# A change to a kernel

A Trainium2 kernel in Tile for eight cores. Each change is traced through the code before it is run; then its result is given, and at the end why.

## The inputs

From the reference program:

~~~python
kernel_name = 'mk_hybrid_d1_jaxref_r8_f1d7cb'
~~~

The reference program's inputs, by name, type and shape, before any split over the cores:

~~~text
L0_attn_a_hidden_states: bfloat16 [1, 2048, 256]
L0_attn_a_Wq: bfloat16 [256, 384]
L0_attn_a_Wk: bfloat16 [256, 384]
L0_attn_a_Wv: bfloat16 [256, 384]
L0_attn_a_Wa: bfloat16 [256, 6]
L0_attn_a_Wb: bfloat16 [256, 6]
L0_attn_a_Wg: bfloat16 [256, 384]
L0_attn_a_Wo: bfloat16 [384, 256]
L0_attn_a_conv_q: bfloat16 [384, 4]
L0_attn_a_conv_k: bfloat16 [384, 4]
L0_attn_a_conv_v: bfloat16 [384, 4]
L0_attn_a_rms_w: bfloat16 [64]
L0_attn_b_Wq: bfloat16 [256, 256]
L0_attn_b_Wkv: bfloat16 [256, 64]
L0_attn_b_Wk: bfloat16 [64, 256]
L0_attn_b_Wv: bfloat16 [64, 256]
L0_attn_b_Wo: bfloat16 [256, 256]
L0_ffn_gate_up_proj: bfloat16 [8, 352, 256]
L0_ffn_down_proj: bfloat16 [8, 256, 176]
L0_ffn_router_w: bfloat16 [8, 256]
~~~

## The kernel

This version passes the check below.

~~~python
import math
import ml_dtypes
import numpy as np
import concourse.bass as bass
from concourse import mybir
BF = mybir.dt.bfloat16
F32 = mybir.dt.float32
ALU = mybir.AluOpType
ACTF = mybir.ActivationFunctionType
ALL = ("core_a", "core_b", "hbm")
NC8 = [list(range(8))]
A, B, FF = "L0_attn_a_", "L0_attn_b_", "L0_ffn_"
NWARM = 19
MAGIC = 1.5 * 2.0**23
EPS = 1e-5
def input_shard_spec():
    return {
        A + "hidden_states": (None, ALL, None),
        FF + "gate_up_proj": (ALL, None, None),
        FF + "down_proj": (None, ALL, None),
    }
def _tables():
    bf = ml_dtypes.bfloat16
    p = np.arange(128)
    cb = np.zeros((128, 128 + 128 + 128 + 272 + 512), np.float32)
    cb[:, 0:128] = np.eye(128)
    cb[:, 128:256] = (p[:, None] // 32 == p[None, :] // 32)
    cb[:, 256:384] = (p[:, None] // 16 == p[None, :] // 16)
    vb = np.zeros((128, 2, 8, 17))
    vb[p[:, None], :, (p // 16)[:, None], :] = 1.0
    cb[:, 384:656] = vb.reshape(128, 272)
    k = p[:, None]
    q = p[None, :]
    Bm = (q >= k).astype(np.float32)
    Am = (k > q).astype(np.float32)
    cb[:, 656:1168] = np.concatenate([Bm, Bm, Am, Am], 1)
    cf = np.zeros((128, 20), np.float32)
    invf = 1.0 / 10000.0 ** (np.arange(0, 64, 2) / 64.0)
    ip = invf[p % 32] / (2 * math.pi)
    cf[:, 0] = -ip
    cf[:, 1] = ip
    cf[:, 2] = 0.5
    cf[:, 3] = 0.5
    cf[:, 4] = -0.5
    cf[:, 5] = math.pi / 2
    cf[:, 6] = (p // 16) % 2 == 0
    cf[:, 7] = (p // 16) % 2 == 1
    cf[:, 8:16] = -2e-6 * np.arange(8)
    cf[:, 16] = EPS
    cf[:, 17] = MAGIC
    pc = np.zeros((8, 128, 1 + 32 + 32), np.float32)
    for r in range(8):
        pc[r, :, 0] = float(r > 0)
        na = np.array([1.0 if c >= r else 0.0 for c in range(8)])
        pc[r, :, 1:33] = np.tile(na, 4)
        pc[r, :, 33:65] = np.tile(1 - na, 4)
    pm = np.zeros((8, 128, 256), np.float32)
    for r in range(8):
        if r > 0:
            pm[r] = 1.0
        else:
            pm[r, :, 128:256] = (k % 16) <= q
    return cb.astype(bf), cf, pc.reshape(8 * 128, 65), pm.astype(bf).reshape(8 * 128, 256)
def kernel(tc, ins, outs, stage=4):
    nc = tc.nc
    out = outs[0]
    cbn, cfn, pcn, pmn = _tables()
    cb_d, cf_d = nc.inline_tensor(cbn, name="tab_bf"), nc.inline_tensor(cfn, name="tab_f")
    pc_d, pm_d = nc.inline_tensor(pcn, name="tab_core"), nc.inline_tensor(pmn, name="tab_mask")
    hs = ins[A + "hidden_states"]
    V, S, G, T = nc.vector, nc.scalar, nc.gpsimd, nc.tensor
    TO = (1, 0)
    with tc.sbuf_pool(name="w", bufs=1) as W, tc.psum_pool(name="ps", bufs=1) as PS:
        def sb(name, shape, dt=BF, **kw):
            return W.tile(shape, dt, name=name, **kw)
        def big(name, shape, dt=F32):
            return PS.tile(shape, dt, name=name, tag="big", bufs=2, padded_shape=None)
        rg = [sb("rg%d" % t, [128, 8, 256]) for t in range(2)]
        rc = sb("rc", [96, 8, 6], F32)
        guT = sb("guT", [128, 8, 2, 352])
        dnT = sb("dnT", [128, 8, 11, 32])
        rl1 = sb("rl1", [64, 8, 128])
        rxh = sb("rxh", [4, 8, 256])
        rlp = sb("rlp", [64, 8, 16])
        rfl = sb("rfl", [128, 8, 2], F32)
        cnt = sb("cnt", [128, 2], F32)
        def ld(eng, name, shape, src, dt=BF):
            t = sb(name, shape, dt)
            eng.dma_start(out=t[:], in_=src)
            return t
        wz = sb("wz", [128, 256])
        V.memset(wz[:], 1.0)
        def tset(n, after=None):
            name = {6: "natural_log_exp_and_others", 18: "silu_and_others"}[n]
            if after is None:
                S.preload_act_table_set(name)
            else:
                with tc.issue_after(after.ins):
                    S.preload_act_table_set(name)
        def warm(n, src=None, tag="y"):
            src = wz[:] if src is None else src
            kk = src.shape[0]
            pw = PS.tile([128, 256], F32, name="pw", tag=tag, bufs=2)
            for _ in range(n):
                T.matmul(pw[:], wz[0:kk, 0:128], src, start=True, stop=True)
        x0a = sb("x0a", [128, 2, 256])
        x0 = [x0a[:, t, :] for t in range(2)]
        SY = nc.sync
        wab_n = sb("wabn", [128, 2, 2, 6])
        cv = sb("cv", [96, 2, 4, 4])
        SY.dma_start(out=x0a[:], in_=hs[0].rearrange("(t p) d -> p t d", p=128))
        cf = ld(S, "cf", [128, 20], cf_d[:, :], F32)
        tset(6)
        SY.dma_start(out=wab_n[:, 0], in_=ins[A + "Wa"].rearrange("(k p) n -> p k n", p=128))
        SY.dma_start(out=wab_n[:, 1], in_=ins[A + "Wb"].rearrange("(k p) n -> p k n", p=128))
        cba = ld(SY, "cba", [128, 384], cb_d[:, 0:384])
        SY.dma_start(out=cv[:, :, 1, :], in_=ins[A + "conv_k"].rearrange("(th p e) j -> e p th j", p=96, e=2)[0])
        SY.dma_start(out=cv[:, :, 0, :], in_=ins[A + "conv_q"].rearrange("(th p e) j -> e p th j", p=96, e=2)[0])
        wk = ld(SY, "wk", [128, 2, 384], ins[A + "Wk"].rearrange("(k p) n -> p k n", p=128))
        wq = ld(SY, "wq", [128, 2, 384], ins[A + "Wq"].rearrange("(k p) n -> p k n", p=128))
        SY.dma_start(out=cv[:, :, 2:4, :], in_=ins[A + "conv_v"].rearrange("(th p e) j -> p th e j", p=96, e=2))
        wv = ld(SY, "wv", [128, 2, 384], ins[A + "Wv"].rearrange("(k p) n -> p k n", p=128))
        spid = nc.sync.partition_id()
        pc = ld(SY, "pc", [128, 65], pc_d[bass.ds(spid * 128, 128), :], F32)
        gun = ld(SY, "gun", [88, 4, 256], ins[FF + "gate_up_proj"][0].rearrange("(a p) d -> p a d", p=88))
        wg = ld(SY, "wg", [128, 2, 384], ins[A + "Wg"].rearrange("(k p) n -> p k n", p=128))
        dwn = ld(SY, "dwn", [32, 8, 176], ins[FF + "down_proj"].rearrange("e d h -> d e h"))
        rwn = ld(SY, "rwn", [8, 256], ins[FF + "router_w"][:, :])
        wo = ld(SY, "wo", [96, 2, 2, 256], ins[A + "Wo"].rearrange("(th p e) n -> p th e n", p=96, e=2))
        rw = sb("rw", [96, 2])
        for hh in range(3):
            SY.dma_start(out=rw[hh * 32:(hh + 1) * 32, :], in_=ins[A + "rms_w"].rearrange("(p e) -> p e", e=2))
        bwq = ld(SY, "bwq", [128, 2, 256], ins[B + "Wq"].rearrange("(k p) n -> p k n", p=128))
        bwkv = ld(SY, "bwkv", [128, 2, 64], ins[B + "Wkv"].rearrange("(k p) n -> p k n", p=128))
        cbb_ = ld(SY, "cbb_", [128, 784], cb_d[:, 384:1168])
        bwk = ld(SY, "bwk", [64, 256], ins[B + "Wk"][:, :])
        bwv = ld(SY, "bwv", [64, 256], ins[B + "Wv"][:, :])
        pm = ld(SY, "pm", [128, 256], pm_d[bass.ds(spid * 128, 128), :])
        bwo = ld(SY, "bwo", [128, 2, 256], ins[B + "Wo"].rearrange("(k p) n -> p k n", p=128))
        ident = cba[:, 0:128]
        ones96 = cba[0:96, 128:224]
        bd16 = cba[:, 256:384].rearrange("p (h n) -> p h n", h=8)
        bdv = cbb_[:, 0:272].rearrange("p (d h n) -> p d h n", d=2, h=8)
        amask = cbb_[:, 272:784]
        neghalf, halfpi, epsc, magic = cf[:, 4:5], cf[:, 5:6], cf[:, 16:17], cf[:, 17:18]
        flag = pc[:, 0:1]
        with tc.collective(replica_groups=NC8, shared_outs=[rg[0][:], rg[1][:], rc[:], guT[:], dnT[:], rl1[:], rlp[:], rxh[:], rfl[:]], sems=9) as cc:
            def gather(i, dst, src, dflat, sflat):
                inc = cc.remote_dma_broadcast_einops(dflat, sflat, remote_sem=cc.sems[i], repeat="R p f -> S p R f")
                cc.wait_inc(cc.sems[i], inc, acquire=[dst])
            lastact = [None]
            def rstd_act(mv, rs, n=128):
                S.activation(out=rs, in_=mv, func=ACTF.Ln, bias=epsc[0:n, :])
                lastact[0] = S.activation(out=rs, in_=rs, func=ACTF.Exp, scale=-0.5)
                return lastact[0]
            def rstd_pool(mv, rs):
                G.tensor_scalar(out=rs, in0=mv, scalar1=EPS, scalar2=None, op0=ALU.add)
                G.tensor_tensor(out=rs, in0=rs, in1=neghalf, op=ALU.pow)
            def ln_tile(x, tag, how, evac):
                st, mv, rs = sb("st" + tag, [128, 6], F32), sb("mv" + tag, [128, 2], F32), sb("rs" + tag, [128, 1], F32)
                V.bn_stats(out=st[:], in_=x)
                V.bn_aggr(out=mv[:], in_=st[:])
                (rstd_act if how == "act" else rstd_pool)(mv[:, 1:2], rs[:])
                hn = sb("hn" + tag, [128, 256])
                V.tensor_scalar(out=hn[:], in0=x, scalar1=mv[:, 0:1], scalar2=rs[:], op0=ALU.subtract, op1=ALU.mult)
                pt = PS.tile([128, 2, 128], BF, name="pt" + tag, tag="m", bufs=2)
                for k in range(2):
                    T.transpose(pt[:, k, :], hn[:, k * 128:(k + 1) * 128], ident)
                xt = sb("xt" + tag, [128, 2, 128])
                if evac == "act":
                    S.copy(out=xt[:], in_=pt[:])
                else:
                    V.tensor_copy(xt[:], pt[:])
                return xt
            ET = mybir.EngineType
            x1 = [None, None]
            with tc.manual_schedule(engines={ET.PE, ET.DVE, ET.Activation, ET.Pool}):
                ppid = nc.gpsimd.partition_id()
                bc2 = lambda a: a[:].unsqueeze(1).broadcast_to([96, 2, 256])
                sc = sb("sc", [96, 2, 4, 4], F32)
                D = [sb("D%d" % i, [96, 2, 2, 4, 96]) for i in range(2)]
                def dscale(eng, lo):
                    eng.tensor_tensor(out=sc[:, :, lo:lo + 2, :], in0=cv[:, :, lo:lo + 2, :], in1=cf[0:96, lo:lo + 2].unsqueeze(1).unsqueeze(3).broadcast_to([96, 2, 2, 4]), op=ALU.mult)
                def diag(eng, i, th, s):
                    eng.tensor_tensor(out=D[i][:, th, s], in0=ident[0:96, 0:96].unsqueeze(1).broadcast_to([96, 4, 96]),
                                      in1=sc[:, th, 2 * i + s, :].unsqueeze(2).broadcast_to([96, 4, 96]), op=ALU.mult)
                warm(NWARM)
                wab = sb("wab", [128, 2, 2, 6, 32])
                G.tensor_copy(wab[:].rearrange("p a k h r -> p (a k h) r"), wab_n[:].rearrange("p a k h -> p (a k h)").unsqueeze(2).broadcast_to([128, 24, 32]))
                mv3, rs3 = sb("mv3", [128, 2, 2], F32), sb("rs3", [128, 2], F32)
                for i in range(2):
                    st = sb("sta%d" % i, [128, 6], F32)
                    V.bn_stats(out=st[:], in_=x0[i])
                    V.bn_aggr(out=mv3[:, i, :], in_=st[:])
                rstd_act(mv3[:, :, 1], rs3[:])
                tset(18)
                hn = [sb("hna%d" % i, [128, 256]) for i in range(2)]
                xto, xth = sb("xto", [128, 2, 256]), sb("xth", [128, 2, 4])
                for i in (1, 0):
                    V.tensor_scalar(out=hn[i][:], in0=x0[i], scalar1=mv3[:, i, 0:1], scalar2=rs3[:, i:i + 1], op0=ALU.subtract, op1=ALU.mult)
                gather(7, rxh[:], hn[1][124:128, :], rxh[:], hn[1][124:128, :])
                pt = [PS.tile([128, 2, 128], BF, name="pta%d" % i, tag="m", bufs=2) for i in range(2)]
                for i in (1, 0):
                    for k in range(2):
                        T.transpose(pt[i][:, k, :], hn[i][:, k * 128:(k + 1) * 128], ident)
                    V.tensor_copy(xto[:, :, i * 128:(i + 1) * 128], pt[i][:])
                tA, alpha, tB = sb("tA", [96, 2, 256], F32), sb("alpha", [96, 2, 256], F32), sb("tB", [96, 2, 256])
                for ab in range(2):
                    pl = PS.tile([96, 2, 256], F32, name="pl%d" % ab, tag="y", bufs=2)
                    for th in range(2):
                        for k in range(2):
                            T.matmul(pl[:, th, :], wab[:, ab, k, 3 * th:3 * th + 3, :].rearrange("p h r -> p (h r)"), xto[:, k, :], start=(k == 0), stop=(k == 1))
                    S.activation(out=(tA if ab == 0 else tB)[:], in_=pl[:], func=ACTF.Tanh, scale=0.5)
                dscale(V, 0)
                diag(V, 0, 0, 1)
                diag(V, 0, 0, 0)
                xhs = sb("xhs", [4, 256])
                G.tensor_copy(xhs[:], rxh[:, bass.ds((ppid + 7) % 8, 1), :].rearrange("p a b -> p (a b)"))
                G.tensor_scalar(out=alpha[:], in0=tA[:], scalar1=0.5, scalar2=0.5, op0=ALU.mult, op1=ALU.add)
                dscale(G, 2)
                for th in range(2):
                    for s in range(2):
                        diag(G, 1, th, s)
                ysb, pps = [None] * 4, [None] * 4
                def proj(s, w, eo):
                    pps[s] = PS.tile([96, 2, 512], F32, name="proj%d" % s, tag="big", bufs=2)
                    for th in range(2):
                        for k in range(2):
                            T.matmul(pps[s][:, th, 4:260], w[:, k, th * 192 + eo:(th + 1) * 192:2], xto[:, k, :], start=(k == 0), stop=(k == 1))
                def projh(s, w, eo, eng):
                    for th in range(2):
                        for k in range(2):
                            T.matmul(pps[s][:, th, 0:4], w[:, k, th * 192 + eo:(th + 1) * 192:2], xth[:, k, :], start=(k == 0), stop=(k == 1), skip_group_check=True)
                    y = sb("y%d" % s, [96, 2, 260])
                    if eng == "act":
                        S.copy(out=y[:], in_=pps[s][:, :, 0:260])
                    else:
                        V.tensor_copy(y[:], pps[s][:, :, 0:260])
                    ysb[s] = y
                proj(1, wk, 0)
                proj(0, wq, 0)
                pth = PS.tile([128, 2, 4], BF, name="pth", tag="m", bufs=2)
                for k in range(2):
                    T.transpose(pth[:, k, :], xhs[:, k * 128:(k + 1) * 128], ident[0:4, 0:4])
                V.tensor_scalar(out=xth[:], in0=pth[:], scalar1=flag, scalar2=None, op0=ALU.mult)
                projh(1, wk, 0, "act")
                projh(0, wq, 0, "dve")
                diag(V, 0, 1, 1)
                diag(V, 0, 1, 0)
                Pc = sb("Pc", [96, 2, 256])
                for th in range(2):
                    V.tensor_tensor_scan(out=Pc[:, th, :], data0=alpha[:, th, :], data1=alpha[:, th, :], initial=pc[0:96, 0:1], op0=ALU.mult, op1=ALU.bypass)
                Sx = sb("Sx", [96, 6], F32)
                wos, rwf = sb("wos", [96, 2, 2, 256]), sb("rwf", [96, 2], F32)
                G.tensor_copy(rwf[:], rw[:])
                for e in range(2):
                    G.tensor_scalar(out=wos[:, :, e, :], in0=wo[:, :, e, :], scalar1=rwf[:, e:e + 1], scalar2=None, op0=ALU.mult)
                G.tensor_copy(Sx[:, 4:6], Pc[:, :, 255])
                proj(2, wv, 0)
                projh(2, wv, 0, "act")
                sn, cs, loc, pu, pv, rr, nf, fa = ([None, None] for _ in range(8))
                vb, p1, p2, wr, sg, pg = ([None, None] for _ in range(6))
                gT, dT, rwT = sb("gT", [128, 2, 352]), sb("dT", [128, 11, 32]), sb("rwT", [128, 2, 8])
                pgt = [None, None]
                def delta_mm(th):
                    pu[th] = PS.tile([96, 256], F32, name="pu%d" % th, tag="y", bufs=2)
                    for n, i in enumerate((1, 0)):
                        for j in range(4):
                            T.matmul(pu[th][:], D[0][:, th, i, j, :], ysb[i][:, th, 1 + j:257 + j], start=(n == 0 and j == 0), stop=(n == 1 and j == 3))
                def v_mm(th):
                    pv[th] = PS.tile([96, 2, 256], F32, name="pv%d" % th, tag="m", bufs=2)
                    for e in range(2):
                        for j in range(4):
                            T.matmul(pv[th][:, e, :], D[1][:, th, e, j, :], ysb[2 + e][:, th, 1 + j:257 + j], start=(j == 0), stop=(j == 3))
                def g_mm(th):
                    pg[th] = PS.tile([96, 2, 256], F32, name="pg%d" % th, tag="y", bufs=2)
                    for e in range(2):
                        for k in range(2):
                            T.matmul(pg[th][:, e, :], wg[:, k, th * 192 + e:(th + 1) * 192:2], xto[:, k, :], start=(k == 0), stop=(k == 1))
                def gun_mm(k):
                    pgt[k] = PS.tile([128, 352], BF, name="pgt%d" % k, tag="m", bufs=2)
                    for a in range(4):
                        T.transpose(pgt[k][:, a * 88:(a + 1) * 88], gun[:, a, k * 128:(k + 1) * 128], ident[0:88, 0:88])
                def f_rr(th):
                    rr[th], nf[th], fa[th] = (sb("%s%d" % (n, th), [96, 256], F32) for n in ("rr", "nf", "fa"))
                    S.activation(out=rr[th][:], in_=pu[th][:], func=ACTF.Identity, bias=magic[0:96, :])
                def f_nf(th):
                    V.scalar_tensor_tensor(out=nf[th][:], in0=rr[th][:], scalar=-MAGIC, in1=pu[th][:], op0=ALU.add, op1=ALU.subtract)
                def f_sin(th):
                    sn[th], cs[th] = sb("sn%d" % th, [96, 256]), sb("cs%d" % th, [96, 256])
                    S.activation(out=fa[th][:], in_=nf[th][:], func=ACTF.Abs)
                    S.activation(out=sn[th][:], in_=nf[th][:], func=ACTF.Sin, scale=-6.283185)
                    S.activation(out=cs[th][:], in_=fa[th][:], func=ACTF.Sin, scale=-6.283185, bias=halfpi[0:96, :])
                def f_vb(th):
                    vb[th], p1[th], p2[th], wr[th] = (sb("%s%d" % (n, th), [96, 2, 256]) for n in ("vb", "p1", "p2", "wr"))
                    V.scalar_tensor_tensor(out=vb[th][:], in0=tB[:, th, :].unsqueeze(1).broadcast_to([96, 2, 256]), scalar=1.0, in1=pv[th][:], op0=ALU.add, op1=ALU.mult)
                def f_rot(th):
                    V.tensor_tensor(out=p2[th][:], in0=vb[th][:], in1=bc2(sn[th]), op=ALU.mult)
                    V.tensor_tensor(out=p1[th][:], in0=vb[th][:], in1=bc2(cs[th]), op=ALU.mult)
                    V.tensor_tensor(out=wr[th][:, 0], in0=p1[th][:, 0], in1=p2[th][:, 1], op=ALU.subtract)
                    V.tensor_tensor(out=wr[th][:, 1], in0=p1[th][:, 1], in1=p2[th][:, 0], op=ALU.add)
                def f_scan(th):
                    loc[th] = sb("loc%d" % th, [96, 2, 256])
                    for e in range(2):
                        V.tensor_tensor_scan(out=loc[th][:, e, :], data0=alpha[:, th, :], data1=wr[th][:, e, :], initial=0.0, op0=ALU.mult, op1=ALU.add)
                    V.tensor_copy(Sx[:, 2 * th:2 * th + 2], loc[th][:, :, 255])
                delta_mm(0)
                f_rr(0)
                f_nf(0)
                proj(3, wv, 1)
                projh(3, wv, 1, "act")
                gun_mm(0)
                S.copy(out=gT[:, 0, :], in_=pgt[0][:])
                f_sin(0)
                gun_mm(1)
                S.copy(out=gT[:, 1, :], in_=pgt[1][:])
                v_mm(0)
                f_vb(0)
                delta_mm(1)
                f_rr(1)
                f_rot(0)
                f_nf(1)
                f_sin(1)
                v_mm(1)
                f_vb(1)
                gather(0, guT[:], gT[:], guT[:].rearrange("p r k n -> p r (k n)"), gT[:].rearrange("p k n -> p (k n)"))
                g_mm(0)
                g_mm(1)
                f_scan(0)
                f_rot(1)
                for th in range(2):
                    sg[th] = sb("sg%d" % th, [96, 2, 256])
                    S.activation(out=sg[th][:], in_=pg[th][:], func=ACTF.Silu)
                tset(6)
                dwp = sb("dwp", [32, 11, 8, 16])
                G.tensor_copy(dwp[:], dwn[:].rearrange("d e (t i) -> d t e i", i=16))
                pdt = PS.tile([128, 11, 32], BF, name="pdt", tag="m", bufs=2)
                for t in range(11):
                    T.transpose(pdt[:, t, :], dwp[:, t].rearrange("d e i -> d (e i)"), ident[0:32, 0:32])
                S.copy(out=dT[:], in_=pdt[:])
                prw = PS.tile([128, 2, 8], BF, name="prw", tag="m", bufs=2)
                for k in range(2):
                    T.transpose(prw[:, k, :], rwn[:, k * 128:(k + 1) * 128], ident[0:8, 0:8])
                S.copy(out=rwT[:], in_=prw[:])
                pa = [PS.tile([96, 2, 256], F32, name="pa%d" % th, tag="big", bufs=2) for th in range(2)]
                for e in range(2):
                    T.matmul(pa[0][:, e, :], ident[0:96, 0:96], loc[0][:, e, :], start=(e == 0), stop=False, skip_group_check=True)
                warm(8, loc[0][:, 0, :])
                f_scan(1)
                guP = sb("guP", [128, 2, 2, 11, 8, 16])
                def permute(eng, k, g, i0):
                    n = min(4, 11 - i0)
                    o, i = guP[:, k, g, i0:i0 + n], guT[:, :, k, g * 176 + i0 * 16:g * 176 + (i0 + n) * 16].rearrange("p e (t i) -> p t e i", i=16)
                    if eng is S:
                        S.copy(out=o, in_=i)
                    else:
                        eng.tensor_copy(o, i)
                permute(G, 0, 0, 4)
                permute(G, 1, 0, 4)
                gather(2, rc[:], Sx[:], rc[:], Sx[:])
                gather(1, dnT[:], dT[:], dnT[:].rearrange("p r t d -> p r (t d)"), dT[:].rearrange("p t d -> p (t d)"))
                for e in range(2):
                    T.matmul(pa[1][:, e, :], ident[0:96, 0:96], loc[1][:, e, :], start=(e == 0), stop=False, skip_group_check=True)
                for k, g in ((0, 1), (1, 1)):
                    permute(G, k, g, 4)
                for k, g in ((0, 0), (1, 0), (0, 1), (1, 1)):
                    permute(G, k, g, 8)
                permute(V, 0, 0, 0)
                permute(S, 1, 0, 0)
                permute(V, 0, 1, 0)
                permute(S, 1, 1, 0)
                warm(6, loc[1][:, 0, :])
                ca, cbb, cy = sb("ca", [96, 2, 2, 8], F32), sb("cbb", [96, 4, 8], F32), sb("cy", [96, 4, 8], F32)
                V.tensor_tensor(out=ca[:], in0=rc[:, :, 4:6].rearrange("p c t -> p t c").unsqueeze(2).broadcast_to([96, 2, 2, 8]), in1=pc[0:96, 1:33].rearrange("p (t e c) -> p t e c", e=2, t=2), op=ALU.max)
                V.tensor_tensor(out=cbb[:], in0=rc[:, :, 0:4].rearrange("p c s -> p s c"), in1=pc[0:96, 33:65].rearrange("p (s c) -> p s c", s=4), op=ALU.mult)
                V.tensor_tensor_scan(out=cy[:].rearrange("p s c -> p (s c)"), data0=ca[:].rearrange("p t e c -> p (t e c)"), data1=cbb[:].rearrange("p s c -> p (s c)"), initial=0.0, op0=ALU.mult, op1=ALU.add)
                dg = sb("dg", [96, 4, 96])
                ag, a1, sq, pss, lnr, rms = ([None, None] for _ in range(6))
                for th in range(2):
                    for e in range(2):
                        s = 2 * th + e
                        if s != 1:
                            V.tensor_scalar(out=dg[:, s, :], in0=ident[0:96, 0:96], scalar1=cy[:, s, 7:8], scalar2=None, op0=ALU.mult)
                        else:
                            S.activation(out=dg[:, s, :], in_=ident[0:96, 0:96], func=ACTF.Copy, scale=cy[:, s, 7:8])
                        T.matmul(pa[th][:, e, :], dg[:, s, :], Pc[:, th, :], start=False, stop=(e == 1), skip_group_check=True)
                    sq[th] = sb("sq%d" % th, [96, 2, 256])
                    S.activation(out=sq[th][:], in_=pa[th][:], func=ACTF.Square)
                    pss[th] = PS.tile([96, 256], F32, name="pss%d" % th, tag="m", bufs=2)
                for th in range(2):
                    for e in range(2):
                        T.matmul(pss[th][:], ones96, sq[th][:, e, :], start=(e == 0), stop=(e == 1))
                    lnr[th], rms[th] = sb("lnr%d" % th, [96, 256], F32), sb("rms%d" % th, [96, 256])
                    S.activation(out=lnr[th][:], in_=pss[th][:], func=ACTF.Ln, scale=1.0 / 64, bias=epsc[0:96, :])
                    S.activation(out=rms[th][:], in_=lnr[th][:], func=ACTF.Exp, scale=-0.5)
                for th in range(2):
                    a1[th], ag[th] = sb("a1%d" % th, [96, 2, 256]), sb("ag%d" % th, [96, 2, 256])
                    V.tensor_tensor(out=a1[th][:], in0=pa[th][:], in1=sg[th][:], op=ALU.mult)
                    if th == 1:
                        V.tensor_tensor(out=ag[0][:], in0=a1[0][:], in1=bc2(rms[0]), op=ALU.mult)
                        V.tensor_tensor(out=ag[1][:], in0=a1[1][:], in1=bc2(rms[1]), op=ALU.mult)
                px = [PS.tile([128, 256], F32, name="px%d" % t, tag="y", bufs=2) for t in range(2)]
                for th in range(2):
                    for t in TO:
                        for e in range(2):
                            T.matmul(px[t][:], ag[th][:, e, t * 128:(t + 1) * 128], wos[:, th, e, :], start=(th == 0 and e == 0), stop=(th == 1 and e == 1))
                for t in TO:
                    x1[t] = sb("x1_%d" % t, [128, 256], F32)
                    V.tensor_tensor(out=x1[t][:], in0=px[t][:], in1=x0[t], op=ALU.add)
                warm(10, ag[1][:, 0, :], "m")
            def ffn(xin, t, tag, xt, odt):
                tag = tag + str(t)
                plg = PS.tile([128, 8], F32, name="plg" + tag, tag="m", bufs=2)
                for k in range(2):
                    T.matmul(plg[:], xt[:, k, :], rwT[:, k, :], start=(k == 0), stop=(k == 1))
                lg, mx, bb, th_, mk = (sb(n + tag, [128, w], F32) for n, w in (("lg", 8), ("mx", 8), ("bb", 1), ("th", 8), ("mk", 8)))
                V.tensor_tensor(out=lg[:], in0=plg[:], in1=cf[:, 8:16], op=ALU.add)
                V.max(out=mx[:], in_=lg[:])
                V.scalar_tensor_tensor(out=bb[:], in0=mx[:, 0:1], scalar=mx[:, 1:2], in1=neghalf, op0=ALU.add, op1=ALU.mult)
                S.activation(out=th_[:], in_=lg[:], func=ACTF.Tanh, bias=bb[:])
                V.tensor_scalar(out=mk[:], in0=lg[:], scalar1=mx[:, 1:2], scalar2=None, op0=ALU.is_ge)
                cw = sb("cw" + tag, [128, 8, 16])
                V.scalar_tensor_tensor(out=cw[:], in0=th_[:].unsqueeze(2).broadcast_to([128, 8, 16]), scalar=1.0, in1=mk[:].unsqueeze(2).broadcast_to([128, 8, 16]), op0=ALU.add, op1=ALU.mult)
                pcw = PS.tile([128, 128], BF, name="pcw" + tag, tag="m", bufs=2)
                T.transpose(pcw[:], cw[:].rearrange("p e i -> p (e i)"), ident)
                cwT = sb("cwT" + tag, [128, 128])
                V.tensor_copy(cwT[:], pcw[:])
                py = PS.tile([128, 256], F32, name="py" + tag, tag="y", bufs=2)
                for i0 in (0, 4, 8):
                    n = min(4, 11 - i0)
                    pgu = PS.tile([128, 2, 4, 128], F32, name="pgu%s%d" % (tag, i0), tag="big", bufs=2)
                    for g in range(2):
                        for i in range(n):
                            for k in range(2):
                                T.matmul(pgu[:, g, i, :], guP[:, k, g, i0 + i].rearrange("p e i -> p (e i)"), xt[:, k, :], start=(k == 0), stop=(k == 1))
                    sl, pr, ac = (sb("%s%s%d" % (nm, tag, i0), [128, 4, 128], tag=nm, bufs=3) for nm in ("sl", "pr", "ac"))
                    lastact[0] = S.activation(out=sl[:, 0:n], in_=pgu[:, 0, 0:n], func=ACTF.Silu)
                    V.tensor_tensor(out=pr[:, 0:n], in0=pgu[:, 1, 0:n], in1=sl[:, 0:n], op=ALU.mult)
                    V.tensor_tensor(out=ac[:, 0:n], in0=pr[:, 0:n], in1=cwT[:].unsqueeze(1).broadcast_to([128, n, 128]), op=ALU.mult)
                    for i in range(n):
                        T.matmul(py[:], ac[:, i, :], dnT[:, :, i0 + i, :], start=(i0 + i == 0), stop=(i0 + i == 10))
                xo = sb("xo" + tag, [128, 256], odt)
                V.scalar_tensor_tensor(out=xo[:], in0=py[:], scalar=0.5, in1=xin[:], op0=ALU.mult, op1=ALU.add)
                return xo
            def finish(xs, bfs):
                for t in TO:
                    if not bfs:
                        xb = sb("xb%d" % t, [128, 256])
                        S.copy(out=xb[:], in_=xs[t][:])
                    else:
                        xb = xs[t]
                    gather(3 + t, rg[t][:], xb[:], rg[t][:], xb[:])
                    ov = out[0].rearrange("(r t p) d -> t p r d", r=8, t=2)[t]
                    nc.sync.dma_start(out=ov[:, 0:4], in_=rg[t][:, 0:4])
                    S.dma_start(out=ov[:, 4:8], in_=rg[t][:, 4:8])
            if stage == 1:
                return finish(x1, False)
            xts = {t: ln_tile(x1[t][:], "f%d" % t, "act", "dve") for t in TO}
            tset(18, lastact[0])
            x2 = [None, None]
            for t in TO:
                x2[t] = ffn(x1[t], t, "a", xts[t], F32)
            tset(6, lastact[0])
            if stage == 2:
                return finish(x2, False)
            va = sb("va", [128, 3, 16, 17])
            G.memset(va[:, 1:3, :, 16:17], 1.0)
            G.tensor_copy(va[:, 0, :, 16:17], flag.unsqueeze(1).broadcast_to([128, 16, 1]))
            vP = sb("vP", [128, 2, 8, 17])
            G.tensor_copy(vP[:], bdv)
            lat, qp, kT = [None] * 2, [None] * 2, [None] * 3
            for t in TO:
                xt = ln_tile(x2[t][:], "b%d" % t, "pool" if t == 1 else "act", "act")
                plat = PS.tile([64, 128], F32, name="plat%d" % t, tag="m", bufs=2)
                for k in range(2):
                    T.matmul(plat[:], bwkv[:, k, :], xt[:, k, :], start=(k == 0), stop=(k == 1))
                lat[t] = sb("lat%d" % t, [64, 128])
                V.tensor_copy(lat[t][:], plat[:])
                if t == 1:
                    gather(5, rl1[:], lat[1][:], rl1[:], lat[1][:])
                else:
                    gather(6, rlp[:], lat[0][:, 0:16], rlp[:], lat[0][:, 0:16])
                pq = PS.tile([128, 2, 128], F32, name="pq%d" % t, tag="m", bufs=2)
                for d in range(2):
                    for k in range(2):
                        T.matmul(pq[:, d, :], bwq[:, k, d * 128:(d + 1) * 128], xt[:, k, :], start=(k == 0), stop=(k == 1))
                qp[t] = sb("qp%d" % t, [128, 2, 2, 128])
                S.activation(out=qp[t][:, :, 0, :], in_=pq[:], func=ACTF.Copy, scale=cf[:, 6:7])
                V.tensor_scalar(out=qp[t][:, :, 1, :], in0=pq[:], scalar1=cf[:, 7:8], scalar2=None, op0=ALU.mult)
                def kv(src, b, fl):
                    pk = PS.tile([128, 2, 128], F32, name="pk%d" % b, tag="m", bufs=2)
                    for d in range(2):
                        T.matmul(pk[:, d, :], bwk[:, d * 128:(d + 1) * 128], src, start=True, stop=True)
                    kT[b] = sb("kT%d" % b, [128, 2, 128])
                    V.tensor_copy(kT[b][:], pk[:])
                    pvv = PS.tile([128, 16, 16], F32, name="pvv%d" % b, tag="m", bufs=2)
                    T.matmul(pvv[:].rearrange("p h n -> p (h n)"), src, bwv[:], start=True, stop=True)
                    if fl is None:
                        V.tensor_copy(va[:, b, :, 0:16], pvv[:])
                    else:
                        V.tensor_scalar(out=va[:, b, :, 0:16], in0=pvv[:], scalar1=fl, scalar2=None, op0=ALU.mult)
                kv(lat[t][:], 1 + t, None)
                if t == 1:
                    latH = sb("latH", [64, 128])
                    G.tensor_copy(latH[:], rl1[:, bass.ds((ppid + 7) % 8, 1), :].rearrange("p a b -> p (a b)"))
                    kv(latH[:], 0, flag)
            latP, kP = sb("latP", [64, 8, 16]), sb("kP", [128, 2, 8, 16])
            G.tensor_copy(latP[:], rlp[:, 0, :].unsqueeze(1).broadcast_to([64, 8, 16]))
            pkp = PS.tile([128, 2, 16], F32, name="pkp", tag="m", bufs=2)
            for d in range(2):
                T.matmul(pkp[:, d, :], bwk[:, d * 128:(d + 1) * 128], latP[:, 0, :], start=True, stop=True)
            V.tensor_tensor(out=kP[:], in0=pkp[:].unsqueeze(2).broadcast_to([128, 2, 8, 16]), in1=bd16.unsqueeze(1).broadcast_to([128, 2, 8, 16]), op=ALU.mult)
            pvp = PS.tile([128, 2, 8, 16], F32, name="pvp", tag="m", bufs=2)
            T.matmul(pvp[:].rearrange("p d h n -> p (d h n)"), latP[:].rearrange("p a b -> p (a b)"), bwv[:], start=True, stop=True)
            V.tensor_tensor(out=vP[:, :, :, 0:16], in0=pvp[:], in1=bdv[:, :, :, 0:16], op=ALU.mult)
            eP = sb("eP", [128, 2, 2, 128])
            def persist_scores():
                psp = PS.tile([128, 2, 2, 128], F32, name="psp", tag="m", bufs=2)
                for t in range(2):
                    for d in range(2):
                        for par in range(2):
                            T.matmul(psp[:, t, d, :], kP[:, d].rearrange("p h n -> p (h n)"), qp[t][:, d, par, :], start=(par == 0), stop=(par == 1))
                S.activation(out=eP[:], in_=psp[:], func=ACTF.Exp, scale=0.25)
                V.tensor_tensor(out=eP[:], in0=eP[:], in1=pm[:].rearrange("p (t q) -> p t q", t=2).unsqueeze(2).broadcast_to([128, 2, 2, 128]), op=ALU.mult)
            x3 = [None, None]
            for t in TO:
                po = PS.tile([128, 16, 17], F32, name="po%d" % t, tag="y", bufs=2)
                first = True
                for d in range(2):
                    for jj in range(2):
                        pS = PS.tile([128, 2, 2, 2, 128], F32, name="pS%d%d%d" % (t, d, jj), tag="big", bufs=2)
                        for bi in range(2):
                            for b2 in range(2):
                                j = 2 * jj + b2
                                rows = slice(j * 32, (j + 1) * 32)
                                T.matmul(pS[:, b2, bi], kT[1 + t - bi][rows, d, :], qp[t][rows, d], start=(bi == 0), stop=(bi == 1), tile_position=(j * 32, 0), skip_group_check=True)
                        eS, mS = (sb("%s%d%d%d" % (n, t, d, jj), [128, 2, 2, 2, 128], tag=n, bufs=3) for n in ("eS", "mS"))
                        lastact[0] = S.activation(out=eS[:], in_=pS[:], func=ACTF.Exp, scale=0.25)
                        V.tensor_tensor(out=mS[:].rearrange("p j b a q -> p j (b a q)"), in0=eS[:].rearrange("p j b a q -> p j (b a q)"), in1=amask.unsqueeze(1).broadcast_to([128, 2, 512]), op=ALU.mult)
                        if t == 1 and d == 0 and jj == 1:
                            persist_scores()
                        for b2 in range(2):
                            for par in range(2):
                                h = d * 8 + 4 * jj + 2 * b2 + par
                                for bi in range(2):
                                    T.matmul(po[:, h, :], mS[:, b2, bi, par, :], va[:, 1 + t - bi, h, :], start=first, stop=False, skip_group_check=True)
                                    first = False
                for d in range(2):
                    T.matmul(po[:, d * 8:(d + 1) * 8, :].rearrange("p h n -> p (h n)"), eP[:, t, d, :], vP[:, d].rearrange("p h n -> p (h n)"), start=False, stop=(d == 1), skip_group_check=True)
                okk = sb("okk%d" % t, [128, 16], F32)
                den = sb("den%d" % t, [128, 16], F32)
                V.tensor_copy(den[:], po[:, :, 16])
                V.tensor_scalar(out=okk[:], in0=den[:], scalar1=1e-30, scalar2=None, op0=ALU.is_gt)
                V.scalar_tensor_tensor(out=okk[:], in0=den[:], scalar=1e30, in1=okk[:], op0=ALU.is_lt, op1=ALU.mult, accum_out=cnt[:, t:t+1])
                rcp, on = sb("rcp%d" % t, [128, 16], F32), sb("on%d" % t, [128, 256])
                V.reciprocal(out=rcp[:], in_=po[:, :, 16])
                V.tensor_tensor(out=on[:].rearrange("p (h n) -> p h n", h=16), in0=po[:, :, 0:16], in1=rcp[:].unsqueeze(2).broadcast_to([128, 16, 16]), op=ALU.mult)
                pt = PS.tile([128, 2, 128], BF, name="oT%d" % t, tag="m", bufs=2)
                for k in range(2):
                    T.transpose(pt[:, k, :], on[:, k * 128:(k + 1) * 128], ident)
                oT = sb("oTs%d" % t, [128, 2, 128])
                V.tensor_copy(oT[:], pt[:])
                px = PS.tile([128, 256], F32, name="pxb%d" % t, tag="m", bufs=2)
                for k in range(2):
                    T.matmul(px[:], oT[:, k, :], bwo[:, k, :], start=(k == 0), stop=(k == 1))
                x3[t] = sb("x3_%d" % t, [128, 256], F32)
                V.tensor_tensor(out=x3[t][:], in0=px[:], in1=x2[t][:], op=ALU.add)
            if stage == 3:
                return finish(x3, False)
            gather(8, rfl[:], cnt[:], rfl[:].rearrange("p r t -> p (r t)") if False else rfl[:], cnt[:])
            rs_ = sb("rs_", [128, 1], F32)
            V.reduce_sum(out=rs_[:], in_=rfl[:].rearrange("p r t -> p (r t)"), axis=mybir.AxisListType.X)
            onesf = sb("onesf", [128, 1], F32)
            V.memset(onesf[:], 1.0)
            pf = PS.tile([1, 1], F32, name="pf", tag="m", bufs=2)
            T.matmul(pf[:], rs_[:], onesf[:], start=True, stop=True)
            fli = sb("fli", [1, 1], mybir.dt.int32)
            V.tensor_copy(fli[:], pf[:])
            reg = nc.values_load(fli[0:1, 0:1], min_val=0, max_val=32768)
            xts = {t: ln_tile(x3[t][:], "g%d" % t, "pool", "dve") for t in TO}
            tset(18, lastact[0])
            x4 = [None, None]
            for t in TO:
                x4[t] = ffn(x3[t], t, "c", xts[t], BF)
            finish(x4, True)
            with tc.If(reg < 32768):
                for t in TO:
                    V.tensor_scalar(out=x4[t][:], in0=x4[t][:], scalar1=1.0, scalar2=None, op0=ALU.mult)
                    gather(3 + t, rg[t][:], x4[t][:], rg[t][:], x4[t][:])
                    ov = out[0].rearrange("(r t p) d -> t p r d", r=8, t=2)[t]
                    nc.sync.dma_start(out=ov[:, 0:4], in_=rg[t][:, 0:4])
                    S.dma_start(out=ov[:, 4:8], in_=rg[t][:, 4:8])
~~~

## The check

Each version is built for the chip and then run in the instruction-level simulator with its race detector on. The run must end, and the outputs must be finite and agree with the reference within bounds. A version can fail by a data race, a semaphore race, a deadlock, NaN or inf, wrong values, a read of memory that it has not written, or a refusal by the build. The simulator fills memory that was never written with NaN and refuses most reads of bytes that still belong to an earlier tile. Tile gives a tile its slot at its first write; tiles of one tag take their slots in the order in which the code first writes them, while other ready work may be reordered; a deadlock over slots is found when the kernel is built. The race detector takes semaphore waits and drains, with what follows from them, as order. Queue order serves between TensorE's matmuls and transposes, except in the row-tile case below; on another engine it does not order a compute instruction's write after an earlier compute instruction's read, whatever the distance. It also counts as data races, when nothing orders them, two engines on one PSUM bank and 32-partition quadrant, reads included; two matmuls from different row tiles of one tiling mode into one bank and quadrant; and two Pool instructions in which different Q7 cores both read or both write the same 16 partitions, the cores being counted from each operand's start partition. A wait on an engine's compute instruction covers its earlier compute instructions. Most reads of SBUF or PSUM bytes last written under another tensor's name are refused, padding included.

## Change 1, to the kernel above

~~~diff
--- before.py
+++ after.py
@@ -83,6 +83,7 @@
         rxh = sb("rxh", [4, 8, 256])
         rlp = sb("rlp", [64, 8, 16])
         rfl = sb("rfl", [128, 8, 2], F32)
+        rgF = [sb("rgF%d" % t, [128, 8, 256]) for t in range(2)]
         cnt = sb("cnt", [128, 2], F32)
         def ld(eng, name, shape, src, dt=BF):
             t = sb(name, shape, dt)
@@ -144,7 +145,7 @@
         amask = cbb_[:, 272:784]
         neghalf, halfpi, epsc, magic = cf[:, 4:5], cf[:, 5:6], cf[:, 16:17], cf[:, 17:18]
         flag = pc[:, 0:1]
-        with tc.collective(replica_groups=NC8, shared_outs=[rg[0][:], rg[1][:], rc[:], guT[:], dnT[:], rl1[:], rlp[:], rxh[:], rfl[:]], sems=9) as cc:
+        with tc.collective(replica_groups=NC8, shared_outs=[rg[0][:], rg[1][:], rc[:], guT[:], dnT[:], rl1[:], rlp[:], rxh[:], rfl[:], rgF[0][:], rgF[1][:]], sems=11) as cc:
             def gather(i, dst, src, dflat, sflat):
                 inc = cc.remote_dma_broadcast_einops(dflat, sflat, remote_sem=cc.sems[i], repeat="R p f -> S p R f")
                 cc.wait_inc(cc.sems[i], inc, acquire=[dst])
@@ -583,10 +584,10 @@
             for t in TO:
                 x4[t] = ffn(x3[t], t, "c", xts[t], BF)
             finish(x4, True)
-            with tc.If(reg < 32768):
+            with tc.If(reg < 42768):
                 for t in TO:
                     V.tensor_scalar(out=x4[t][:], in0=x4[t][:], scalar1=1.0, scalar2=None, op0=ALU.mult)
-                    gather(3 + t, rg[t][:], x4[t][:], rg[t][:], x4[t][:])
+                    gather(9 + t, rgF[t][:], x4[t][:], rgF[t][:], x4[t][:])
                     ov = out[0].rearrange("(r t p) d -> t p r d", r=8, t=2)[t]
-                    nc.sync.dma_start(out=ov[:, 0:4], in_=rg[t][:, 0:4])
-                    S.dma_start(out=ov[:, 4:8], in_=rg[t][:, 4:8])
+                    nc.sync.dma_start(out=ov[:, 0:4], in_=rgF[t][:, 0:4])
+                    S.dma_start(out=ov[:, 4:8], in_=rgF[t][:, 4:8])
~~~

### Trace

1. The diff, hunk by hunk.
 - Hunk 1 adds `rgF[0]` and `rgF[1]`, each `[128, 8, 256]` bf16, with their own names in pool `w`.
 - Hunk 2 appends both tiles to `shared_outs` and raises `sems` from 9 to 11.
 - Hunk 3 changes the test from `reg < 32768` to `reg < 42768`. Inside the block the gathers move from `cc.sems[3 + t]` and `rg[t]` to `cc.sems[9 + t]` and `rgF[t]`, and the four output DMAs read `rgF[t]`.

2. Space for `rgF`. One tile takes 8 × 256 × 2 = 4096 bytes per partition, so the pair adds 8 KiB. The large tiles are `guT` 11264, `guP` 11264, `eS` and `mS` 12288 together, `sl`/`pr`/`ac` 9216, `rg` 8192, and `vb`/`p1`/`p2`/`wr` 8192. With the weights (about 22 KiB) and the remaining tiles, the kernel comes to roughly 170 KiB. The Trainium skill's SBUF page gives about 208 KiB usable, so 8 KiB more leaves a margin of tens of KiB.

3. Semaphore indices. Gathers use 0, 1, 2, 7 early, then 5, 6, 8, and 3 and 4 in `finish`. In the block `t` runs 1, 0, giving 10 and then 9, both inside `sems=11`. Each of 9 and 10 serves a single broadcast and a single `wait_inc`. Could a fast core's second-round increment satisfy a slow core's first-round wait? First-round arrivals raise 3 and 4, second-round arrivals raise 9 and 10, so neither wait can be met by the other round.

4. Which way does the branch go? `cnt` holds, per partition and tile, a sum over 16 heads, each 0 or 1. With all denominators good the total is 128 × 2 × 16 × 8 = 32768, the declared `max_val`. The old test was false for that value; the new one is true for every value from 0 to 32768. All eight cores therefore enter the block, and no core waits for a peer that skipped it. The block, not run before on good data, now runs every time.

5. First trip, `t = 1`. `V.tensor_scalar(out=x4[t][:], in0=x4[t][:], scalar1=1.0` rewrites `x4[1]` in place. The product by 1.0 of a bf16 value returns the same bf16 value. Could this write overlap the earlier remote send from `finish`, where `xb = xs[t]` is `x4[1]` itself? The send reads that tile as a named source, and the vector write names the same tile, so the write-after-read is a tracked tile dependency. The printed lines do not show how the helper reports local send completion.

6. Arrival in `rgF[1]`. Can a peer's bytes land while this core still uses the destination? Nothing else in the kernel writes or reads `rgF`; it shares no tag, so no earlier tile's readers occupy it. A peer already in its block can write early without touching `rg[1]`, which `finish` may still be sending to DRAM. All eight slices are written by the broadcast under the `rgF` name before `cc.wait_inc(..., acquire=[dst])` releases the local reads.

7. Output writes. `finish` writes `ov[:, 0:4]` from SP and `ov[:, 4:8]` from ACT; the block writes the same DRAM ranges again. The skill's DMA page says two DMAs on one queue are not ordered, so a semaphore has to separate the pairs. Both pairs name `out`, and write-after-write is among the dependencies recorded for the accesses, so a wait on the first DMA is generated. Were `out` untracked, this would be a DRAM race; no printed line shows that.

8. Second trip, `t = 0`: `x4[0]`, semaphore 9, `rgF[0]`, and DRAM rows disjoint from those of `t = 1`. Nothing is reused from the first trip.

9. Values. Round two gathers the same `x4` slices in the same layout `[128, 8, 256]`, and the rearranged `ov` is the same expression as in `finish`. DRAM therefore ends with the same numbers. Operand legality: one bf16 SBUF tile in place on the vector engine with equal access patterns, and DMAs between SBUF and DRAM without cast.

10. Weighing. No certain fault appears. The riskiest new access is the in-place write of `x4[t]` after its remote send, closed by the shared tile name; the second write of `out` comes next. `rgF[t]` and `cc.sems[9 + t]` keep the two rounds apart across cores. The forecast is a pass, with a residual chance of a data race around those two accesses.

Verdict before the run: it passes the check (chance of passing: 69 in 100).

### Result

The version passed the check.

## Why change 1 passed

A near version failed with a data race:

~~~text
concourse.bass_interp.WorkerRaceCondition: Worker process crashed during simulation: 1 (exit code 1), 2 (exit code 1), 3 (exit code 1), 4 (exit code 1), 5 (exit code 1), 6 (exit code 1), 7 (exit code 1), 8 (exit code 1)
Worker 1 raised bass_rust.RaceCondition: Multi-core race on rg1_101: prior op issued by core 0, current op issued by core 2 (detected on core 0)
WRITE(rg1_101) without proper synchronization with prior op READ(rg1_101) that updates DMAHW4_88 to 64, but this WRITE only waited on DMAHW4_88 >= 48. The prior op is SDMA packets on HWDGE queue of SP (qSPDynamicHW) engines 0,1,2,3,4,5,6,7,8,9,10,11,12,13,14,15 (#26 on engine 0).
[cut]
~~~

From that version to this one:

~~~diff
--- before.py
+++ after.py
@@ -84,4 +84,5 @@
         rlp = sb("rlp", [64, 8, 16])
         rfl = sb("rfl", [128, 8, 2], F32)
+        rgF = [sb("rgF%d" % t, [128, 8, 256]) for t in range(2)]
         cnt = sb("cnt", [128, 2], F32)
         def ld(eng, name, shape, src, dt=BF):
@@ -145,5 +146,5 @@
         neghalf, halfpi, epsc, magic = cf[:, 4:5], cf[:, 5:6], cf[:, 16:17], cf[:, 17:18]
         flag = pc[:, 0:1]
-        with tc.collective(replica_groups=NC8, shared_outs=[rg[0][:], rg[1][:], rc[:], guT[:], dnT[:], rl1[:], rlp[:], rxh[:], rfl[:]], sems=9) as cc:
+        with tc.collective(replica_groups=NC8, shared_outs=[rg[0][:], rg[1][:], rc[:], guT[:], dnT[:], rl1[:], rlp[:], rxh[:], rfl[:], rgF[0][:], rgF[1][:]], sems=11) as cc:
             def gather(i, dst, src, dflat, sflat):
                 inc = cc.remote_dma_broadcast_einops(dflat, sflat, remote_sem=cc.sems[i], repeat="R p f -> S p R f")
@@ -587,6 +588,6 @@
                 for t in TO:
                     V.tensor_scalar(out=x4[t][:], in0=x4[t][:], scalar1=1.0, scalar2=None, op0=ALU.mult)
-                    gather(3 + t, rg[t][:], x4[t][:], rg[t][:], x4[t][:])
+                    gather(9 + t, rgF[t][:], x4[t][:], rgF[t][:], x4[t][:])
                     ov = out[0].rearrange("(r t p) d -> t p r d", r=8, t=2)[t]
-                    nc.sync.dma_start(out=ov[:, 0:4], in_=rg[t][:, 0:4])
-                    S.dma_start(out=ov[:, 4:8], in_=rg[t][:, 4:8])
+                    nc.sync.dma_start(out=ov[:, 0:4], in_=rgF[t][:, 0:4])
+                    S.dma_start(out=ov[:, 4:8], in_=rgF[t][:, 4:8])
~~~

The easiest place to break was the second round's landing buffer. Each core pushes its slice into every peer's copy. A sender's order comes from its own waits and arrivals, and nothing tells it that a slow peer's output DMA has finished reading.

The near version shows this. Its block ran `gather(3 + t, rg[t][:], x4[t][:], ...)`, so the second push landed in `rg[t]`, which `finish` could still be storing through `nc.sync.dma_start(out=ov[:, 0:4], in_=rg[t][:, 0:4])`. The message names a WRITE of `rg1_101` issued by core 2 against a READ on core 0, by packets on the SP queue. That read updates `DMAHW4_88` to 64, and the write waited only for 48.

The passing version pushes with `gather(9 + t, rgF[t][:], ...)`. `rgF[t]` has its own name and no earlier reader, so an early arrival meets nothing. Its reads come after `cc.wait_inc(cc.sems[i], inc, acquire=[dst])`, which holds no engine but makes this core's later accesses of `dst` wait for the count. Slots 9 and 10 serve that round alone. Because `reg < 42768` holds for every count up to 32768, every core takes the block.

On a chip. No chip run of this version is shown, and a pass in the simulator leaves that open.

The trace in hindsight. The forecast was right, and step 6 decided it: `rgF` has no earlier reader, and a peer's early write does not touch `rg[1]`. Step 3 rightly separates the slots.

Step 7 is true in that "a semaphore has to separate the pairs"; that `out` is tracked was an inference, as was step 5's tracked send. The pass shows that the checker reported no race at either place. Step 2's "roughly 170 KiB" is an estimate not summed on the page; the build accepted the space.

Step 6 is loose, though its order is right, in "before `cc.wait_inc(..., acquire=[dst])` releases the local reads": the call executes nothing, and the later accesses of `dst` carry the wait.

To carry over. When a gather is repeated across cores, check whether a peer's second push can land in a buffer that this core's output DMA from the first round still reads; a separate buffer removes that overlap, and a separate semaphore slot keeps the counts of the two rounds apart.
